# A change to a kernel

A Trainium2 kernel in raw Bass. Each change is traced through the code before it is run; then its result is given, and at the end why.

## The inputs

From the reference program:

~~~python
kernel_name = 'mk_perceiver_d4_seqx_r8_e424c1'
~~~

The reference program's inputs, by name, type and shape:

~~~text
x: float32 [2, 128, 256]
ctx_2048: float32 [2, 2048, 256]
mask_BxS2_ik0: int32 [2, 2048]
mask_Bx1xSxS_fk0: float32 [2, 1, 128, 128]
mask_BxS2_ff1: float32 [2, 2048]
L0_xattn_Wq: float32 [256, 256]
L0_xattn_Wg: float32 [256, 256]
L0_xattn_bg: float32 [256]
L0_xattn_Wkv: float32 [512, 256]
L0_xattn_Wo: float32 [256, 256]
L0_attn_Wq: float32 [256, 256]
L0_attn_bq: float32 [256]
L0_attn_Wk: float32 [256, 256]
L0_attn_bk: float32 [256]
L0_attn_Wv: float32 [256, 256]
L0_attn_bv: float32 [256]
L0_attn_Wo: float32 [256, 256]
L0_attn_bo: float32 [256]
L0_ffn_W1: float32 [1024, 256]
L0_ffn_W2: float32 [256, 1024]
L0_ffn_W3: float32 [1024, 256]
L1_xattn_Wq: float32 [256, 256]
L1_xattn_bq: float32 [256]
L1_xattn_Wk: float32 [256, 256]
L1_xattn_bk: float32 [256]
L1_xattn_Wv: float32 [256, 256]
L1_xattn_bv: float32 [256]
L1_xattn_Wo: float32 [256, 256]
L1_xattn_bo: float32 [256]
L1_xattn_ln_gamma: float32 [256]
L1_xattn_ln_beta: float32 [256]
L1_xattn_residual_scale: float32 []
L1_attn_w_qkv: float32 [256, 6144]
L1_attn_w_o: float32 [2048, 256]
L1_ffn_weight: float32 [256, 256]
L1_ffn_norm_weight: float32 [256]
L2_xattn_Wq: float32 [256, 256]
L2_xattn_Wk: float32 [256, 256]
L2_xattn_Wv: float32 [256, 256]
L2_xattn_Wo: float32 [256, 256]
L2_xattn_gate: float32 [1, 32, 1, 1]
L2_attn_wq_a: float32 [256, 64]
L2_attn_q_a_norm_w: float32 [64]
L2_attn_wq_b: float32 [64, 2048]
L2_attn_wkv_a: float32 [256, 128]
L2_attn_kv_a_norm_w: float32 [64]
L2_attn_wkv_b: float32 [64, 2048]
L2_attn_wo: float32 [1024, 256]
L2_ffn_W_up: float32 [1024, 256]
L2_ffn_b_up: float32 [1024]
L2_ffn_W_down: float32 [128, 1024]
L2_ffn_b_down: float32 [128]
L2_ffn_W_q: float32 [1024, 128]
L2_ffn_keys: float32 [8, 45, 2, 64]
L2_ffn_down_embed: float32 [2048, 128]
L2_ffn_up_embed: float32 [2048, 256]
L3_xattn_Wq: float32 [256, 256]
L3_xattn_bq: float32 [256]
L3_xattn_Wk: float32 [256, 256]
L3_xattn_bk: float32 [256]
L3_xattn_Wv: float32 [256, 256]
L3_xattn_bv: float32 [256]
L3_xattn_Wqf: float32 [64, 16]
L3_xattn_Wkf: float32 [64, 16]
L3_xattn_Wo: float32 [256, 256]
L3_xattn_bo: float32 [256]
L3_attn_Wq: float32 [256, 256]
L3_attn_Wk: float32 [256, 256]
L3_attn_Wv: float32 [256, 256]
L3_attn_Wo: float32 [256, 256]
L3_ffn_gate_w: float32 [256, 64]
L3_ffn_bias: float32 [64]
L3_ffn_w_gate: float32 [64, 256, 96]
L3_ffn_w_up: float32 [64, 256, 96]
L3_ffn_w_down: float32 [64, 96, 256]
L3_ffn_ws_gate: float32 [256, 96]
L3_ffn_ws_up: float32 [256, 96]
L3_ffn_ws_down: float32 [96, 256]
~~~

## The kernel

This version passes the check below. Parts that the changes do not touch are left out, as marked.

~~~python
from contextlib import ExitStack
import numpy as np
import concourse.bass as bass
from concourse import mybir
ALU = mybir.AluOpType
ACT = mybir.ActivationFunctionType
AX = mybir.AxisListType.X
F32 = mybir.dt.float32
BF16 = mybir.dt.bfloat16
I32 = mybir.dt.int32
U32 = mybir.dt.uint32
P = 128
B = 2
D = 256
KC = D // P
T = B * P
S2 = 2048
NT = S2 // P
# ... lines 19 to 76 left out
def tiles(w):
    k, n = w.shape[0] // P, w.shape[1]
    return w.reshape(k, P, n).transpose(1, 0, 2).reshape(P, k * n)
# ... lines 80 to 94 left out
        self.at, n = {}, 0
# ... lines 96 to 102 left out
class Layer:
# ... lines 104 to 108 left out
    def sb(self, name, shape, dt=F32):
        return self.stack.enter_context(self.nc.sbuf_tensor(f"{self.name}_{name}", shape, dt))
    def bank(self, name):
        return self.stack.enter_context(self.nc.psum_tensor(f"{self.name}_bank_{name}", [P, 512], F32))
    def banks(self, name, n):
        return self.stack.enter_context(self.nc.psum_tensor(f"{self.name}_banks_{name}", [P, n * 512], F32))
    def sem(self, name):
        s = self.nc.alloc_semaphore(f"{self.name}_{name}")
        self.sems.append(s)
        return s
# ... lines 119 to 134 left out
        self.eng, self.sem, self.n = eng, sem, 0
# ... lines 136 to 139 left out
class InvSqrt:
# ... lines 141 to 143 left out
        self.s_sum, self.s_out = L.sem(f"{name}_plus_eps_ready"), L.sem(f"{name}_inv_sqrt_ready")
    def vector(self, dve, value, eps):
        self.L.nc.vector.tensor_scalar(self.sum[:, :], value, eps, None, ALU.add).then_inc(self.s_sum, 1)
        dve.wait_ge(self.s_out, 1)
    def gpsimd(self, pool):
        pool.wait_ge(self.s_sum, 1)
        self.L.nc.gpsimd.tensor_tensor(self.out[:, :], self.sum[:, :], self.L.env.const("minus_half")[:, 0:self.n],
                                       ALU.pow).then_inc(self.s_out, 1)
class Head:
    def __init__(self, L, bank):
        self.L, self.bank = L, bank
# ... lines 155 to 179 left out
    def scalar(self, act):
        act.wait_ge(self.s_turn, 1)
        self.L.nc.scalar.activation(self.xT[:, :, :].rearrange("p k t -> p (k t)"), self.bank[:, :],
                                    ACT.Copy).then_inc(self.s_xT, 1)
def idle_products(L, bank, n):
    ident = L.env.const("ident")
    for _ in range(n):
        L.nc.tensor.matmul(bank[:, 0:P], ident, ident, start=True, stop=True)
def turn(L, pe, bank, src, s_src, count, s_done):
    nc, ident = L.nc, L.env.const("ident")
# ... lines 190 to 195 left out
class Tail:
    def __init__(self, L, y, bank_t, bank_o, wo, bias=None, ys=B):
        self.L, self.y, self.bank_t, self.bank_o, self.wo, self.bias, self.ys = L, y, bank_t, bank_o, wo, bias, ys
        self.yT = L.sb("yT", [P, KC, T])
        self.s_y = L.sem("y_ready")
        self.s_turn = L.sem("y_turned")
        self.s_yT = L.sem("yT_ready")
        self.s_out = L.sem("out_ready")
    def tensor(self, pe):
# ... lines 205 to 207 left out
        pe.wait_ge(self.s_yT, 1)
# ... lines 209 to 212 left out
        i.then_inc(self.s_out, 1)
    def scalar(self, act):
        act.wait_ge(self.s_turn, 1)
        self.L.nc.scalar.activation(self.yT[:, :, :].rearrange("p k t -> p (k t)"), self.bank_t[:, :],
                                    ACT.Copy).then_inc(self.s_yT, 1)
    def vector(self, dve, chain):
        nc, x = self.L.nc, self.L.env.x[:, :, :].rearrange("p b d -> p (b d)")
        dve.wait_ge(self.s_out, 1)
# ... lines 221 to 225 left out
def project_T(L, bank, w, xT, n_out=KC, cols=T):
# ... lines 227 to 238 left out
class LinearRead:
    VW = P + 1
    def __init__(self, L, banks, qf, y, ys_scale=None):
# ... lines 242 to 245 left out
        self.s_kvd, self.s_att = L.sem("kv_blocks_ready"), L.sem("attended")
# ... lines 247 to 256 left out
    def tensor(self, pe):
        for b in range(B):
# ... lines 259 to 262 left out
            i.then_inc(self.s_att, 1)
    def divide(self, dve, chain, b, eps):
        nc = self.L.nc
        dve.wait_ge(self.s_att, b + 1)
# ... lines 267 to 279 left out
def layer_L0X(env):
# ... lines 281 to 285 left out
    VW = LinearRead.VW
# ... lines 287 to 295 left out
    NB = 3
    kmin = L.sb("k_min", [P, NB, 2 * D])
    kexp = L.sb("k_exp", [P, NB, 2 * D])
    kf = L.sb("k_feature", [P, NB, 2 * D])
# ... lines 300 to 307 left out
    s_m, s_mT, s_sum = L.sem("moments_step"), L.sem("moments_copied"), L.sem("summary_done")
# ... lines 309 to 321 left out
    def _(pe):
# ... lines 323 to 334 left out
        def moments(i):
# ... lines 336 to 338 left out
            for u in range(2):
                n = 2 * t + u
                for d in range(KC):
                    m = nc.tensor.matmul(bank_m[b][:, d * D:(d + 1) * D], tokens[:, 4 * b + n // 4, n % 4, d * P:(d + 1) * P],
                                         kf[:, i % NB, u * D:(u + 1) * D], start=(n == 0 and d == 0), stop=(n == NT - 1),
                                         skip_group_check=True)
            m.then_inc(s_m, 1)
        def summary(b):
            pe.wait_ge(s_mT, b + 1)
            pe.wait_ge(s_ks, (b + 1) * NP)
            for c in range(KC):
                for d in range(KC):
                    nc.tensor.matmul(bank_s[b][:, c * VW:c * VW + P], mT[:, b, d, c * P:(c + 1) * P],
                                     wkv[:, d, D + c * P:D + (c + 1) * P], start=(c == 0 and d == 0), stop=(d == KC - 1),
                                     skip_group_check=True)
# ... lines 354 to 356 left out
            m.then_inc(s_sum, 1)
# ... lines 358 to 380 left out
    def _(act):
        L.begin(act)
        def exp_k(i):
            act.wait_ge(s_kmin, i + 1)
            if i >= NB:
                act.wait_ge(s_kf, i - NB + 1)
            nc.scalar.activation(kexp[:, i % NB, :], kmin[:, i % NB, :], ACT.Exp).then_inc(s_kexp, 1)
        def copy_moments(b):
            act.wait_ge(s_m, (b + 1) * NP)
            nc.scalar.activation(mT[:, b, :, :].rearrange("p k f -> p (k f)"), bank_m[b][:, :], ACT.Copy).then_inc(s_mT, 1)
# ... lines 391 to 403 left out
    def _(dve):
        L.begin(dve)
        chain = Chain(dve, s_chain)
        def k_min(i):
            dve.wait_ge(s_k, i + 1)
            if i >= NB:
                dve.wait_ge(s_kexp, i - NB + 1)
            nc.vector.tensor_scalar(kmin[:, i % NB, :], bank_k[i % 3][:, :], 0.0, None, ALU.min).then_inc(s_kmin, 1)
        def k_feature(i):
            b, t = pairs[i]
            dve.wait_ge(s_kexp, i + 1)
            if i >= NB:
                dve.wait_ge(s_m, i - NB + 1)
            nc.vector.scalar_tensor_tensor(out=kf[:, i % NB, :], in0=bank_k[i % 3][:, :], scalar=0.0,
                                           in1=kexp[:, i % NB, :], op0=ALU.max, op1=ALU.add).then_inc(s_kf, 1)
        def k_add(i):
            b, t = pairs[i]
            dve.wait_ge(s_kf, i + 1)
            if t == 0:
                nc.vector.tensor_copy(ksum[:, b, :], kf[:, i % NB, :]).then_inc(s_ks, 1)
            else:
                dve.wait_ge(s_ks, i)
                nc.vector.tensor_tensor(ksum[:, b, :], ksum[:, b, :], kf[:, i % NB, :], ALU.add).then_inc(s_ks, 1)
        def blocks(b):
            dve.wait_ge(s_sum, b + 1)
# ... lines 429 to 452 left out
        for b in range(B):
            chain(read.divide(dve, chain, b, 1e-6))
            nc.vector.tensor_tensor(y[:, b, :], y[:, b, :], gate[:, b, :], ALU.mult).then_inc(tail.s_y, 1)
# ... lines 456 to 461 left out
def layer_L0A(env):
    L = Layer(env, "L0A")
    nc, w = env.nc, env.weights("L0A")
    wq, wk, wv = (w(n).rearrange("p (k n) -> p k n", k=KC) for n in ("Wq", "Wk", "Wv"))
    VW = LinearRead.VW
# ... lines 467 to 471 left out
    qf, kf = L.sb("q_feature", [P, KC, T]), L.sb("k_feature", [P, B, D])
    vo = L.sb("v_ones", [P, B, KC, VW])
    read = LinearRead(L, bank_s, qf, y)
    s_chain, s_q, s_k, s_v, s_kv, s_sum = (L.sem(n) for n in
# ... lines 476 to 483 left out
    def _(pe):
# ... lines 485 to 489 left out
        project(L, bank_v, wv, head.xT).then_inc(s_v, 1)
        project_T(L, bank_q, wq, head.xT).then_inc(s_q, 1)
        pe.wait_ge(s_kv, 1)
        for b in range(B):
# ... lines 494 to 496 left out
            m.then_inc(s_sum, 1)
# ... lines 498 to 510 left out
    def _(dve):
# ... lines 512 to 532 left out
        for b in range(B):
            dve.wait_ge(s_sum, b + 1)
            read.blocks(dve, chain, b)
        for b in range(B):
            read.divide(dve, chain, b, 1e-6).then_inc(tail.s_y, 1)
# ... lines 538 to 544 left out
def layer_L0F(env):
    L = Layer(env, "L0F")
    nc, w = env.nc, env.weights("L0F")
    w1, w3 = (w(n).rearrange("p (k n) -> p k n", k=KC) for n in ("W1", "W3"))
# ... lines 549 to 645 left out
def layer_L1X(env):
    L = Layer(env, "L1X")
    nc, w = env.nc, env.weights("L1X")
    wq, wk, wv = (w(n).rearrange("p (k n) -> p k n", k=KC) for n in ("Wq", "Wk", "Wv"))
    NH, HD, CLIP = 16, 16, 50.0
    VW = HD + 1
    NPAIR = 3
# ... lines 653 to 660 left out
    kT = L.sb("kT", [P, B, KC, S2])
    vop = L.sb("v_ones", [P, NT, NH * VW + 32 - VW])
    vo = vop[:, :, 0:NH * VW].rearrange("p t (h e) -> p t h e", e=VW)
# ... lines 664 to 679 left out
    per = 2 * NT
# ... lines 681 to 691 left out
    def _(pe):
# ... lines 693 to 712 left out
        def scores(n):
# ... lines 714 to 716 left out
            for c in range(KC):
                for r in range(4):
                    lo, at = 32 * r, (r % 2) * 512 + c * 2 * P
# ... lines 720 to 740 left out
        def turn_read(b):
            pe.wait_ge(s_oc, b + 1)
            if b:
                pe.wait_ge(tail.s_y, b)
            for j in range(4):
                i = nc.tensor.transpose(bank_p[:, j * P:(j + 1) * P], oT[:, j * P:(j + 1) * P], env.const("ident"))
# ... lines 747 to 795 left out
    def _(act):
# ... lines 797 to 802 left out
        def copy_read(b):
# ... lines 804 to 806 left out
            nc.scalar.activation(oT[:, :], bank_o[:, :], ACT.Copy).then_inc(s_oc, 1)
# ... lines 808 to 828 left out
    def _(dve):
# ... lines 830 to 860 left out
        def divide(b):
# ... lines 862 to 865 left out
            nc.vector.tensor_tensor(y[:, b, :].rearrange("p (h e) -> p h e", h=NH), o[:, :, 0:HD],
                                    rden[:, b, :].unsqueeze(2).to_broadcast([P, NH, HD]), ALU.mult).then_inc(tail.s_y, 1)
# ... lines 868 to 881 left out
        dve.wait_ge(tail.s_out, 1)
# ... lines 883 to 901 left out
NG = 16 // HG
# ... lines 903 to 909 left out
def layer_L1A(env):
    L = Layer(env, "L1A")
    nc, w = env.nc, env.weights("L1A")
    SCALE = P ** -0.5
# ... lines 914 to 918 left out
    more = L.sb("groups", [P, NG - 1, 3 * HG * KC * P])
# ... lines 920 to 925 left out
    s_chain, s_qk, s_qkc, s_v, s_vc, s_s, s_nm, s_e, s_pn, s_c, s_val, s_out = (L.sem(n) for n in (
# ... lines 927 to 932 left out
        at = ((part * HG + h) * KC + k) * P
# ... lines 934 to 942 left out
    def _(pe):
# ... lines 944 to 996 left out
        i.then_inc(s_out, 1)
# ... lines 998 to 1003 left out
    def _(act):
        L.begin(act)
        def copy_group(g):
            for h in range(HG):
# ... lines 1008 to 1011 left out
                nc.scalar.activation(qk[:, g % 2, h, :], bank_qk[n % 2][:, :], ACT.Copy).then_inc(s_qkc, 1)
# ... lines 1013 to 1028 left out
    def _(dve):
# ... lines 1030 to 1065 left out
        dve.wait_ge(s_out, 1)
# ... lines 1067 to 1073 left out
def layer_L1F(env):
# ... lines 1075 to 1083 left out
    amax, row, top = L.sb("abs_max", [P, 1]), L.sb("max_row", [1, 1]), L.sb("max_all", [P, 1])
# ... lines 1085 to 1088 left out
    s_chain, s_wabs, s_wsum, s_ms, s_am, s_mT, s_row, s_top, s_xq, s_turn, s_xqT, s_wq, s_out = (L.sem(n) for n in (
# ... lines 1090 to 1098 left out
    def _(pe):
# ... lines 1100 to 1103 left out
        nc.tensor.transpose(bank_m[0:1, 0:P], amax[:, :], env.const("ident")).then_inc(s_mT, 1)
# ... lines 1105 to 1113 left out
        i.then_inc(s_out, 1)
# ... lines 1115 to 1121 left out
    def _(act):
# ... lines 1123 to 1126 left out
        nc.scalar.activation(xqT[:, :, :].rearrange("p k t -> p (k t)"), bank_x[:, :], ACT.Copy).then_inc(s_xqT, 1)
    @block.vector
    def _(dve):
# ... lines 1130 to 1164 left out
        dve.wait_ge(s_out, 1)
# ... lines 1166 to 1169 left out
class SmallAttention:
    G = 4
    LOWEST = float(np.finfo(np.float32).min)
    def __init__(self, L, width, bank_s, bank_t, bank_o, mask):
        self.L, self.w, self.HT, self.NH = L, width, P // width, D // width
        self.bank_s, self.bank_t, self.bank_o, self.mask = bank_s, bank_t, bank_o, mask
        self.per = self.NH // self.G
        self.qT, self.kT = L.sb("self_qT", [P, KC, T]), L.sb("self_kT", [P, KC, T])
        self.qd = L.sb("self_q_blocks", [P, KC, self.HT, P])
        self.vo = L.sb("self_v_ones", [P, B, self.NH, width + 1])
        self.e, self.pT = L.sb("self_exp", [P, 2, self.G, P]), L.sb("self_probsT", [P, 2, self.G * P])
        self.mx, self.inv = L.sb("self_max", [P, 2, self.G]), L.sb("self_inv_den", [P, self.NH])
        self.s_qd, self.s_s, self.s_free, self.s_d, self.s_e, self.s_t, self.s_pT, self.s_o, self.s_y = (L.sem(n) for n in (
# ... lines 1183 to 1208 left out
                i = nc.tensor.transpose(self.bank_t[m % 2][:, h * P:(h + 1) * P], self.e[:, m % 2, h, :], self.L.env.const("ident"))
# ... lines 1210 to 1227 left out
    def scalar(self, act, b):
        nc = self.L.nc
        def copy(m):
# ... lines 1231 to 1233 left out
            nc.scalar.activation(self.pT[:, m % 2, :], self.bank_t[m % 2][:, :], ACT.Copy).then_inc(self.s_pT, 1)
# ... lines 1235 to 1279 left out
def layer_L2X(env):
    L = Layer(env, "L2X")
    nc, w = env.nc, env.weights("L2X")
    wq, wk, wkp, wv = (w(n).rearrange("p (k n) -> p k n", k=KC) for n in ("Wq", "Wk", "Wkp", "Wv"))
    NH, HD, NC, NG = 32, 8, 3, 4
    TRIO = 3 * P
    VW, SCALE = HD + 1, HD ** -0.5
# ... lines 1287 to 1296 left out
    kT = L.sb("self_kT", [P, NC, B, P])
# ... lines 1298 to 1320 left out
    (s_chain, s_set, s_mask, s_tg, s_qkv, s_qro, s_kro, s_svc, s_qr, s_kr, s_qt, s_kt, s_qml, s_qm, s_kTc, s_ck, s_ckc, s_cv, s_cvc,
     s_ss, s_st, s_sd, s_se, s_sturn, s_spT, s_so, s_soc, s_f, s_ft, s_mx, s_mt, s_qx, s_p, s_e, s_o, s_oc, s_sot, s_ot,
     s_sy, s_y) = (L.sem(n) for n in names)
# ... lines 1324 to 1339 left out
    before = [NG * sum(sets[:s]) for s in range(NSTG + 1)]
# ... lines 1341 to 1357 left out
    at = {}
# ... lines 1359 to 1377 left out
    def _(pe):
        L.begin(pe)
        turns = Turns()
        ident = env.const("ident")
# ... lines 1382 to 1480 left out
        project(L, turns.take(pe, s_svc, 1), wv, head.xT).then_inc(s_qkv, 1)
# ... lines 1482 to 1546 left out
        pe.wait_ge(s_y, NSTG)
# ... lines 1548 to 1556 left out
    def _(act):
# ... lines 1558 to 1563 left out
        def context_v(b, j):
# ... lines 1565 to 1568 left out
            nc.scalar.activation(cv[:, 2 * j:2 * j + 2, :, 0:HD],
                                 bank_of(s_cvc, n)[:, :].rearrange("p (t h e) -> p t h e", t=2, h=NH),
                                 ACT.Copy).then_inc(s_cvc, 1)
# ... lines 1572 to 1582 left out
        def self_copy(n):
# ... lines 1584 to 1587 left out
            nc.scalar.activation(spT[:, 0:wd], bank_of(s_spT, n + 1)[:, 0:wd], ACT.Copy).then_inc(s_spT, 1)
        def self_copy_read(n):
# ... lines 1590 to 1594 left out
            nc.scalar.activation(soT[0:wd, g, :], bank_of(s_soc, n + 1)[0:wd, 0:P], ACT.Copy).then_inc(s_soc, 1)
        def copy_read(s):
# ... lines 1597 to 1599 left out
            nc.scalar.activation(oT[:, 0:width(s)], bank_o[:, 0:width(s)], ACT.Copy).then_inc(s_oc, 1)
# ... lines 1601 to 1608 left out
        nc.scalar.activation(sv[:, :, :, 0:HD], bank_of(s_svc, 1)[:, :].rearrange("p (b h e) -> p b h e", b=B, h=NH),
                             ACT.Copy).then_inc(s_svc, 1)
# ... lines 1611 to 1615 left out
        for n, c in enumerate(TURN_C):
            act.wait_ge(s_kt, n + 1)
            nc.scalar.activation(kT[:, c, :, :].rearrange("p b t -> p (b t)"), bank_of(s_kTc, n + 1)[:, 0:T],
                                 ACT.Copy).then_inc(s_kTc, 1)
# ... lines 1620 to 1653 left out
    def _(dve):
        L.begin(dve)
        chain = Chain(dve, s_chain)
        def rope(dst, src, turned, s_roped, s_done):
# ... lines 1658 to 1667 left out
            for g0, g1, n, lo in ((0, 8, 24, 0), (8, 12, 16, 192)):
                hi = lo + (g1 - g0) * n
                nc.vector.tensor_tensor(into[:, :, g0:g1, 8:8 + n], src[:, :, lo:hi].rearrange("p b (g n) -> p b g n", n=n),
                                        tmp[:, :, lo:hi].rearrange("p b (g n) -> p b g n", n=n), ALU.add).then_inc(s_done, 1)
# ... lines 1672 to 1686 left out
        def divide(s):
# ... lines 1688 to 1703 left out
            nc.vector.tensor_tensor(ya[:, 0:cols].rearrange("p (g j e) -> p g j e", g=NG, e=HD), o[:, :, :, 0:HD],
                                    iv.unsqueeze(3).to_broadcast([P, NG, nh, HD]), ALU.mult).then_inc(s_y, 1)
            dve.wait_ge(s_y, s + 1)
            i = nc.vector.tensor_tensor(yc, yc, ya[:, 0:cols], ALU.add)
            if s % NC == NC - 1:
                i.then_inc(tail.s_y, 1)
                dve.wait_ge(tail.s_y, b + 1)
# ... lines 1711 to 1774 left out
FD, VW3 = 64, 17
L3X = Fields([("Wq", KC * D), ("Wk", KC * D), ("Wv", KC * D), ("Wo", KC * D), ("Wqf", 8 * FD), ("Wkf", 8 * FD),
              ("bq", KC), ("bk", KC), ("bv_pairs", 8 * VW3), ("bo", D)])
def pack_L3X(i):
    p = "L3_xattn_"
    wqf = block_diag(i[p + "Wqf"].T, 8).reshape(P, 2, 4, FD).transpose(0, 2, 1, 3).reshape(P, 8 * FD)
    bv = np.asarray(i[p + "bv"]).reshape(2, 2, 4, 16)
    bv = np.concatenate([bv, np.zeros((2, 2, 4, 1), bv.dtype)], 3).transpose(1, 0, 2, 3).reshape(2, 1, 8 * VW3)
    return [tiles(i[p + "Wq"].T), tiles(i[p + "Wk"].T), tiles(i[p + "Wv"].T), tiles(i[p + "Wo"].T),
            wqf, block_diag(i[p + "Wkf"].T, 8), per_channel(i[p + "bq"]), per_channel(i[p + "bk"]),
            np.broadcast_to(bv, (2, 64, 8 * VW3)).reshape(P, 8 * VW3), every_row(i[p + "bo"])]
EXTRA_L3X = {"L3X_mask": lambda i: i["mask_BxS2_ff1"].reshape(B * NT, P).T}
NK, RH, TOP, EMB = 45, 8, 8, P + D
L2F = Fields([("Wup", KC * HID), ("bup", HC), ("Wdown", HC * P), ("bdown", 1), ("bdown_row", P), ("Wq", 2 * RH * 64),
              ("keys", RH * 2 * NK)])
def pack_L2F(i):
    p = "L2_ffn_"
# ... lines 1792 to 1796 left out
    return [tiles(i[p + "W_up"].T), per_channel(i[p + "b_up"]), tiles(i[p + "W_down"].T), per_channel(i[p + "b_down"]),
            every_row(i[p + "b_down"]), tiles(i[p + "W_q"].T), keys.reshape(P, RH * 2 * NK)]
EXTRA_L2F = {"L2F_embed": lambda i: np.concatenate([i["L2_ffn_down_embed"], i["L2_ffn_up_embed"]], 1)}
def layer_L2F(env):
# ... lines 1801 to 1803 left out
    pair = [L.banks(f"pair{j}", 2) for j in range(2)]
    (bank_p0, bank_p1), (bank_x, bank_h) = ([pr[:, j * 512:(j + 1) * 512] for j in range(2)] for pr in pair)
    bank_k = L.bank("keys")
    bank_s = [L.bank(f"sim{j}") for j in range(3)]
    bank_v, bank_kv = bank_s[2], bank_s[0:2]
    bank_e1 = bank_kv[1]
# ... lines 1810 to 1845 left out
    M = Layer(env, "L3X")
    env.layers_begun -= 1
    w3 = env.weights("L3X")
    NH, VW, NPAIR = 16, VW3, 8
    wq3, wk3, wv3 = (w3(n).rearrange("p (k n) -> p k n", k=KC) for n in ("Wq", "Wk", "Wv"))
    mask = M.sb("mask", [P, B * NT])
    kT = M.sb("kT", [P, 2, KC, 512])
    NB = 3
    kf, vo = M.sb("k_features", [P, NB, NPAIR, 2, FD]), M.sb("v_ones", [P, NB, NH * VW])
    kvb = M.sb("kv_with_bias", [P, NPAIR, 2, VW])
    qf = sim[:, :, :, :, :].rearrange("p b u h k -> p (b u h k)")[:, 0:NPAIR * P].rearrange("p (j t) -> p j t", j=NPAIR)
    beside_pairs = pairs[:, :, :, :, :].rearrange("p b h x y -> p (b h x y)")
    y, qT3 = beside_pairs[:, 0:D], beside_pairs[:, D:2 * D].rearrange("p (k t) -> p k t", k=KC)
    kvm = beside_pairs[:, 2 * D:2 * D + 16 * VW].rearrange("p (j u e) -> p j u e", j=NPAIR, u=2)
    yT = M.sb("yT", [P, KC, P])
    z3 = M.sb("z", [P, NH])
    rstd3 = [InvSqrt(M, f"ln_var{b}", 1) for b in range(B)]
    names = ("dve_chain", "mask_loaded", "buffers_set", "normed", "xn_turned", "xT_ready", "q_done", "q_copied", "qf_done", "qf_copied",
             "k_done", "k_copied", "features_done", "features_ready", "v_done", "v_ready", "summary_step",
             "kv_blocks_ready", "attended", "y_ready", "y_turned", "yT_ready", "out_ready", "x0_ready")
    (s_chain3, s_mask, s_set, s_norm3, s_turn3, s_xT3, s_q3, s_q3c, s_qf, s_qfc, s_k, s_kc, s_f, s_fc, s_v, s_vc, s_sum,
     s_kvm, s_att, s_y, s_yt, s_yT, s_out, s_x0) = (M.sem(n) for n in names)
    steps = [(b, t) for b in range(B) for t in range(NT)]
    FRONT, FINISH = 2, 25
    block = env.block
    @block.sync
    def _(sp):
        L.begin(sp)
        env.load_weights(sp, "L3X")
        sp.dma_start(mask[:, :], env.dram["L3X_mask"]).then_inc(s_mask, 16)
        sp.wait_ge(s_simc, 5)
# ... lines 1877 to 1879 left out
    def _(pe):
        L.begin(pe)
        ident = env.const("ident")
        def turned(bank, at, src, b):
            for k in range(KC):
                i = nc.tensor.transpose(bank[:, at + k * P:at + (k + 1) * P], src[:, b, k * P:(k + 1) * P], ident)
# ... lines 1886 to 1903 left out
        def queries(b, js, bank):
            for n, j in enumerate(js):
                i = nc.tensor.matmul(bank[:, n * P:(n + 1) * P], w("Wq")[:, j * P:(j + 1) * P], hT[:, b * P:(b + 1) * P],
# ... lines 1907 to 1956 left out
        def keys(n):
            b, q = divmod(n, 4)
# ... lines 1959 to 1968 left out
        def features(n):
            b, t = steps[n]
            if t % 4 == 0:
                pe.wait_ge(s_kc, 2 * (n // 4 + 1))
            if n == 0:
                pe.wait_ge(s_qc, 3)
            if n == 1:
                pe.wait_ge(s_hnc, 1)
            if n >= 2:
                pe.wait_ge(s_fc, n - 1)
            for c in range(KC):
                for r in range(2):
                    lo, at = 64 * r, r * 512 + c * 4 * FD
                    i = nc.tensor.matmul(pair[n % 2][:, at:at + 4 * FD],
                                         kT[lo:lo + 64, (n // 4) % 2, c, (t % 4) * P:(t % 4 + 1) * P],
                                         w3("Wkf")[lo:lo + 64, r * 4 * FD:(r + 1) * 4 * FD], start=True, stop=True)
                    if c == KC - 1:
                        i.then_inc(s_f, 1)
        def values(n):
            b, t = steps[n]
            if n == 0:
                pe.wait_ge(s_simc, 3)
            else:
                pe.wait_ge(s_vc, n)
            for k in range(KC):
                i = nc.tensor.matmul(bank_v[:, 0:D], env.ctx(k, b, t), wv3[:, k, :], start=(k == 0), stop=(k == KC - 1))
            i.then_inc(s_v, 1)
        def summary(n):
            b, t = steps[n]
            pe.wait_ge(s_fc, n + 1)
            pe.wait_ge(s_vc, n + 1)
            if n == NT:
                pe.wait_ge(s_hnc, B)
            vp = vo[:, n % NB, :].rearrange("p (a u c e) -> p a u c e", a=2, u=2, c=4)
            for j in range(NPAIR):
                c, ct = divmod(j, 4)
                i = nc.tensor.matmul(bank_kv[b][:, j * 2 * VW:(j + 1) * 2 * VW], kf[:, n % NB, j, :, :].rearrange("p r f -> p (r f)"),
                                     vp[:, c, :, ct, :], start=(t == 0 and j == 0), stop=(t == NT - 1), skip_group_check=True)
            i.then_inc(s_sum, 1)
        def finish(b, n, bank_t, bank_q, bank_f, bank_o):
            if n == 0:
                pe.wait_ge(s_norm3, b + 1)
                turned(bank_t, 0, xn, b).then_inc(s_turn3, 1)
            if n == 1:
                pe.wait_ge(s_xT3, b + 1)
                for c in range(KC):
                    for k in range(KC):
# ... lines 2016 to 2018 left out
            if n in (2, 3):
# ... lines 2020 to 2023 left out
                for j in range(4):
                    i = nc.tensor.matmul(bank_f[half][:, j * P:(j + 1) * P], w3("Wqf")[:, j * P:(j + 1) * P],
                                         qT3[:, half, :], start=True, stop=True)
                i.then_inc(s_qf, 1)
            if n == 4:
                pe.wait_ge(s_kvm, b + 1)
                pe.wait_ge(s_qfc, 2 * (b + 1))
                for j in range(NPAIR):
                    i = nc.tensor.matmul(bank_kv[b][:, j * 2 * VW:(j + 1) * 2 * VW], qf[:, j, :],
                                         kvm[:, j, :, :].rearrange("p u e -> p (u e)"), start=True, stop=True)
                i.then_inc(s_att, 1)
            if n == 5:
                pe.wait_ge(s_y, b + 1)
                for k in range(KC):
                    i = nc.tensor.transpose(bank_t[:, k * P:(k + 1) * P], y[:, k * P:(k + 1) * P], ident)
                i.then_inc(s_yt, 1)
            if n == 6:
                pe.wait_ge(s_yT, b + 1)
                for k in range(KC):
                    i = nc.tensor.matmul(bank_o[:, D:2 * D], yT[:, k, :], w3("Wo")[:, k * D:(k + 1) * D],
                                         start=(k == 0), stop=(k == KC - 1))
                i.then_inc(s_out, 1)
        env.wait_weights(pe, "L3X")
        keys(0)
        for n in range(len(steps)):
            features(n)
            values(n)
            if n % 4 == 0 and n // 4 + 1 < len(steps) // 4:
                keys(n // 4 + 1)
            if n:
                summary(n - 1)
            front(n - FRONT)
            if n == FINISH:
                pe.wait_ge(s_kc, 2 * (len(steps) // 4))
            if n - FINISH < 5:
                finish(0, n - FINISH, bank_k, bank_k, (bank_k, bank_k), bank_k)
        summary(len(steps) - 1)
        pe.wait_ge(s_fc, len(steps))
        idle_products(M, bank_v, 10)
        finish(1, 0, bank_k, bank_k, None, bank_k)
        finish(1, 1, bank_k, bank_k, None, bank_k)
        finish(0, 5, bank_kv[0], None, None, None)
        finish(1, 2, None, None, (bank_p0, bank_p1), None)
        finish(1, 3, None, None, (bank_p0, bank_p1), None)
        finish(0, 6, None, None, None, bank_kv[0])
        finish(1, 4, None, None, None, None)
        idle_products(M, bank_v, 4)
        finish(1, 5, bank_k, None, None, None)
        idle_products(M, bank_v, 4)
        finish(1, 6, None, None, None, bank_k)
    @block.gpsimd
    def _(pool):
        L.begin(pool)
        nc.gpsimd.memset(vo[:, :, :], 1.0).then_inc(s_set, 1)
# ... lines 2078 to 2080 left out
        def exp_z(m):
            _, lo, hi = pieces[m]
            pool.wait_ge(s_z, m + 1)
            nc.gpsimd.tensor_tensor(ze[:, m % 3, lo:hi], per_e[:, lo:hi], zz[:, m % 3, lo:hi], ALU.pow).then_inc(s_ze, 1)
        def exp_soft(part):
            b, lo, hi = parts[part]
            pool.wait_ge(s_sh, part + 1)
            many = soft[:, b, lo:hi, :].rearrange("p h k -> p (h k)")
            nc.gpsimd.tensor_tensor(many, per_e[:, 0:(hi - lo) * TOP], many, ALU.pow).then_inc(s_se, 1)
# ... lines 2090 to 2119 left out
    def _(act):
        L.begin(act)
        def copy_turned(b, s, bank, s_out):
            act.wait_ge(s, b + 1)
            nc.scalar.activation(xT[:, :, b * P:(b + 1) * P], bank[:, 0:KC * P].rearrange("p (k t) -> p k t", k=KC),
                                 ACT.Copy).then_inc(s_out, 1)
# ... lines 2126 to 2128 left out
        def copy_queries(b, js, bank, count):
            act.wait_ge(s_q, count)
            nc.scalar.activation(qT[b][:, js, :], bank.rearrange("p (j t) -> p j t", t=P), ACT.Copy).then_inc(s_qc, 1)
        def copy_similarities(out, bank, count):
            act.wait_ge(s_sim, count)
            nc.scalar.activation(out, bank, ACT.Copy).then_inc(s_simc, 1)
# ... lines 2135 to 2147 left out
        for j, bank in enumerate((bank_k, bank_e1)):
# ... lines 2149 to 2160 left out
                copy_queries(1, slice(4 * (n - 1), 4 * n), bank_e1[:, 0:4 * P], n + 3)
            if n in (3, 4):
                copy_similarities(sim[:, 1, n - 3, :, :].rearrange("p h k -> p (h k)"), bank_e1[:, 0:RH * NK], n + 1)
        def copy_keys(n):
            for c in range(KC):
                act.wait_ge(s_k, 2 * n + c + 1)
                if n >= 2:
                    act.wait_ge(s_f, 8 * (n - 1))
                nc.scalar.activation(kT[:, n % 2, c, :], bank_k[:, :], ACT.Identity, bias=w3("bk")[:, c:c + 1]).then_inc(s_kc, 1)
        def finish(b, n, bank_t, bank_q, bank_f):
            if n == 0:
                copy_turned(b, s_turn3, bank_t, s_xT3)
            if n == 1:
                act.wait_ge(s_q3, b + 1)
                for c in range(KC):
                    i = nc.scalar.activation(qT3[:, c, :], bank_q[:, D + c * P:D + (c + 1) * P], ACT.Identity, bias=w3("bq")[:, c:c + 1])
                i.then_inc(s_q3c, 1)
# ... lines 2178 to 2181 left out
            if n == 5:
                act.wait_ge(s_yt, b + 1)
                nc.scalar.activation(yT[:, :, :].rearrange("p k t -> p (k t)"), bank_t[:, 0:KC * P], ACT.Copy).then_inc(s_yT, 1)
# ... lines 2185 to 2188 left out
        for n in range(len(steps)):
            act.wait_ge(s_f, 2 * n + 2)
            if n >= NB:
                act.wait_ge(s_sum, n - NB + 1)
            nc.scalar.activation(kf[:, n % NB, :, :, :].rearrange("p j r f -> p r j f"),
                                 pair[n % 2][:, :].rearrange("p (r j f) -> p r j f", r=2, j=NPAIR), ACT.Relu).then_inc(s_fc, 1)
            vh = vo[:, n % NB, 0:NH * VW].rearrange("p (h e) -> p h e", h=NH)
            nc.scalar.activation(vh[:, :, 16], env.const("ones")[:, 0:NH], ACT.Copy, scale=mask[:, n:n + 1])
            act.wait_ge(s_v, n + 1)
            nc.scalar.activation(vh[:, :, 0:16], bank_v[:, 0:D].rearrange("p (h e) -> p h e", h=NH), ACT.Copy,
                                 scale=mask[:, n:n + 1]).then_inc(s_vc, 1)
            if n == 0:
                act.wait_ge(s_sh, 2)
                nc.scalar.activation(soft[:, 0, :, :], soft[:, 0, :, :], ACT.Exp, scale=-1.0).then_inc(s_se, 1)
            if n % 4 == 0 and n // 4 + 1 < len(steps) // 4:
                copy_keys(n // 4 + 1)
            front(n - FRONT)
            if n - FINISH < 5:
                finish(0, n - FINISH, bank_k, bank_k, (bank_k, bank_k))
        finish(1, 0, bank_k, None, None)
        finish(1, 1, None, bank_k, None)
        finish(0, 5, bank_kv[0], None, None)
        finish(1, 2, None, None, (bank_p0, bank_p1))
        finish(1, 3, None, None, (bank_p0, bank_p1))
        finish(1, 5, bank_k, None, None)
    @block.vector
    def _(dve):
        L.begin(dve)
        chain = Chain(dve, s_chain)
        head.vector(dve, chain)
        env.wait_weights(dve, "L2F")
        for j, bank in enumerate((bank_p0, bank_p1)):
            dve.wait_ge(s_up, j + 1)
            nc.vector.tensor_tensor(g[0][:, j, :].rearrange("p (m t) -> p m t", m=4), bank.rearrange("p (m t) -> p m t", m=4),
                                    w("bup")[:, 4 * j:4 * j + 4].unsqueeze(2).to_broadcast([P, 4, P]), ALU.add).then_inc(s_pre0, 1)
        def hidden(b):
            for j in range(JOBS):
                dve.wait_ge(s_ue, JOBS * b + j + 1)
# ... lines 2227 to 2233 left out
        def choose(b, lo, hi, copied):
            hs, of, m = range(lo, hi), slice(lo, hi), hi - lo
# ... lines 2236 to 2272 left out
        def normalise(b, lo, hi, count):
            dve.wait_ge(s_se, count)
            of = slice(lo, hi)
            chain(nc.vector.tensor_reduce(ssum[:, b, of], soft[:, b, of, :], AX, ALU.add))
            chain(nc.vector.reciprocal(ssum[:, b, of], ssum[:, b, of]))
            chain(nc.vector.tensor_tensor(soft[:, b, of, :], soft[:, b, of, :], ssum[:, b, of].unsqueeze(2).to_broadcast([P, hi - lo, TOP]),
                                          ALU.mult))
        def products(m):
            n, lo, hi = pieces[m]
            b, h = chunks[n]
            r = ring[n]
            if lo:
                dve.wait_ge(s_last, 16 * (hi - lo))
            else:
                dve.wait_ge(s_rows[r], 16 * (TOP * ring[0:n].count(r) + hi))
            down = rows[:, r, lo:hi, 0:P]
            chain(nc.vector.tensor_tensor(down, down, hn[:, b, :].unsqueeze(1).to_broadcast([P, hi - lo, P]), ALU.mult))
            chain(nc.vector.tensor_reduce(zz[:, m % 3, lo:hi], down, AX, ALU.add))
            nc.vector.tensor_tensor(zz[:, m % 3, lo:hi], zz[:, m % 3, lo:hi], soft[:, b, h, lo:hi], ALU.mult).then_inc(s_z, 1)
        def weighted_sum(m):
            n, lo, hi = pieces[m]
# ... lines 2294 to 2296 left out
            chain(nc.vector.tensor_scalar(ze[:, m % 3, lo:hi], ze[:, m % 3, lo:hi], 1.0, None, ALU.add))
            chain(nc.vector.reciprocal(ze[:, m % 3, lo:hi], ze[:, m % 3, lo:hi]))
            dve.wait_ge(s_z, m + 1)
            chain(nc.vector.tensor_tensor(wt[:, m % 3, lo:hi], zz[:, m % 3, lo:hi], ze[:, m % 3, lo:hi], ALU.mult))
            for k in range(lo, hi):
# ... lines 2302 to 2308 left out
        def moments3(b):
            chain3(nc.vector.bn_stats(head.stats[:, b, :], env.x[:, b, :]))
            chain3(nc.vector.bn_aggr(head.mv[:, b, :], head.stats[:, b, :]))
            nc.vector.tensor_scalar(rstd3[b].sum[:, :], head.mv[:, b, 1:2], LN_EPS, None, ALU.add).then_inc(rstd3[b].s_sum, 1)
        def norm3(b):
            dve.wait_ge(rstd3[b].s_out, 1)
            nc.vector.tensor_scalar(xn[:, b, :], env.x[:, b, :], head.mv[:, b, 0:1], rstd3[b].out[:, 0:1],
                                    ALU.subtract, ALU.mult).then_inc(s_norm3, 1)
            chain3(nc.vector.tensor_tensor(env.x[:, b, :], env.x[:, b, :], w3("bo"), ALU.add))
        def kv_blocks(b):
            dve.wait_ge(s_sum, NT * (b + 1))
            t = bank_kv[b][:, 0:NH * VW].rearrange("p (j u e) -> p j u e", j=NPAIR, u=2)
            four = [P, NPAIR, 2, VW]
            chain3(nc.vector.tensor_tensor(
                kvb[:, :, :, :], t[:, :, :, 16:17].to_broadcast(four),
                w3("bv_pairs").rearrange("p (j e) -> p j e", j=NPAIR).unsqueeze(2).to_broadcast(four), ALU.mult))
            chain3(nc.vector.tensor_tensor(kvb[:, :, :, :], kvb[:, :, :, :], t, ALU.add))
            nc.vector.tensor_tensor(
                kvm[:, :, :, :], kvb[:, :, :, :],
                env.const("pair64").rearrange("p (u e) -> p u e", u=2).unsqueeze(1).to_broadcast(four), ALU.mult).then_inc(s_kvm, 1)
        def divided(b):
            dve.wait_ge(s_att, b + 1)
            o = bank_kv[b][:, 0:NH * VW].rearrange("p (h e) -> p h e", h=NH)
# ... lines 2332 to 2339 left out
            i.then_inc(s_y, 1)
        def add_out(b, bank_o):
            dve.wait_ge(s_out, b + 1)
            nc.vector.tensor_tensor(env.x[:, b, :], env.x[:, b, :], bank_o[:, D:2 * D], ALU.add).then_inc(
                env.s_layer if b == B - 1 else s_x0, 1)
# ... lines 2345 to 2373 left out
        add_out(0, bank_kv[0])
        divided(1)
        add_out(1, bank_k)
    M.stack.close()
    L.sems += M.sems
    L.close()
NH2, LAT, ROT = 16, 64, 32
L2A = Fields([("Wa", KC * 3 * LAT), ("norm", 2 * LAT), ("Wq_and_kv", NH2 * P), ("Wqs", NH2 * LAT), ("Wo", 8 * D),
# ... lines 2382 to 2385 left out
    one, cos, sin = np.ones((64, P), np.float32), np.concatenate([cy.T, cy.T], 0), np.concatenate([-sy.T, sy.T], 0)
# ... lines 2387 to 2389 left out
def pack_L2A(i):
# ... lines 2391 to 2393 left out
    qb = i[p + "wq_b"].reshape(LAT, NH2, 2 * LAT)
# ... lines 2395 to 2398 left out
    kvb = i[p + "wkv_b"].reshape(LAT, NH2, 2 * LAT)
    kv = np.concatenate([kvb[:, :, :LAT].reshape(LAT, NH2 * LAT), kvb[:, :, LAT:].reshape(LAT, NH2 * LAT)], 1)
    return [tiles(wa), every_row(np.concatenate([i[p + "q_a_norm_w"], i[p + "kv_a_norm_w"]])),
            np.concatenate([q.reshape(LAT, NH2 * P), kv], 0), full(qs.reshape(LAT, NH2 * LAT)), tiles(i[p + "wo"]), *rope_rows()]
def layer_L2A(env):
# ... lines 2404 to 2406 left out
    G = 4
# ... lines 2408 to 2416 left out
    qT, kT = L.sb("qT", [P, NH2, T]), L.sb("kT", [P, NH2, T])
# ... lines 2418 to 2427 left out
    (s_chain, s_la, s_sq, s_n, s_nt, s_lT, s_kr, s_v, s_vc, s_k, s_kc, s_q, s_qs, s_qc, s_qn, s_s, s_nm, s_e, s_pn, s_t, s_pT,
     s_o, s_oc, s_out) = (L.sem(n) for n in names)
# ... lines 2430 to 2442 left out
    def _(pe):
# ... lines 2444 to 2488 left out
                i = nc.tensor.transpose(bank_t[:, u * P:(u + 1) * P], pn[:, n % 2, u, :], env.const("ident"))
            i.then_inc(s_t, 1)
        def read(n):
# ... lines 2492 to 2495 left out
            for u in range(G):
                h, lo = g * G + u, (u % 2) * LAT
# ... lines 2498 to 2501 left out
        def out_part(n):
# ... lines 2503 to 2505 left out
                i = nc.tensor.matmul(bank_y[:, b * D:(b + 1) * D], oT[:, j, b * P:(b + 1) * P], w("Wo")[:, j * D:(j + 1) * D],
                                     start=(n == 0 and j == 0), stop=(j == NH2 // 2 - 1), skip_group_check=True)
            if n == NU - 1:
                i.then_inc(s_out, 1)
# ... lines 2510 to 2516 left out
            nc.tensor.transpose(bank_o[:, b * P:(b + 1) * P], n3[:, b, 0:P], env.const("ident"))
            i = nc.tensor.transpose(bank_o[:, T + b * P:T + (b + 1) * P], n3[:, b, P:2 * P], env.const("ident"))
# ... lines 2519 to 2544 left out
    def _(act):
        L.begin(act)
        def spread_rope(half):
            for u in range(2):
                lo = LAT * (1 - u)
                nc.scalar.activation(kT[lo:lo + LAT, 8 * half + u:8 * half + 8:2, :],
                                     bank_o[lo:lo + LAT, T:2 * T].unsqueeze(1).to_broadcast([LAT, 4, T]),
                                     ACT.Copy).then_inc(s_kr, 1)
        def copy_k(j):
            act.wait_ge(s_k, j + 1)
            for u in range(2):
                nc.scalar.activation(kT[LAT * u:LAT * (u + 1), 2 * j + u, :], bank_k[LAT * u:LAT * (u + 1), 0:T],
                                     ACT.Copy).then_inc(s_kc, 1)
        def copy(n):
# ... lines 2559 to 2561 left out
            nc.scalar.activation(pT[:, n % 2, :], bank_t[:, :], ACT.Copy).then_inc(s_pT, 1)
# ... lines 2563 to 2568 left out
        nc.scalar.activation(lT[:, :], bank_o[:, 0:T], ACT.Copy).then_inc(s_lT, 1)
# ... lines 2570 to 2589 left out
    def _(dve):
# ... lines 2591 to 2597 left out
        nc.vector.tensor_scalar(inv.sum[:, :], ms[:, :, :].rearrange("p b m -> p (b m)"), 1.0 / LAT, 1e-6,
                                ALU.mult, ALU.add).then_inc(inv.s_sum, 1)
# ... lines 2600 to 2608 left out
        dve.wait_ge(inv.s_out, 1)
# ... lines 2610 to 2663 left out
        dve.wait_ge(s_out, 1)
# ... lines 2665 to 2670 left out
def layer_L3A(env):
    L = Layer(env, "L3A")
    nc, w = env.nc, env.weights("L3A")
    wq, wk, wv = (w(n).rearrange("p (k n) -> p k n", k=KC) for n in ("Wq", "Wk", "Wv"))
# ... lines 2675 to 2679 left out
    at = SmallAttention(L, 16, bank_s, bank_t, bank_o, lambda b: env.const("causal"))
# ... lines 2681 to 2688 left out
    def _(pe):
# ... lines 2690 to 2695 left out
        project(L, bank_v, wv, head.xT).then_inc(s_v, 1)
# ... lines 2697 to 2708 left out
    def _(act):
# ... lines 2710 to 2712 left out
        nc.scalar.activation(at.kT[:, :, :].rearrange("p c t -> p (c t)"), bank_t[1][:, :], ACT.Copy).then_inc(s_kc, 1)
# ... lines 2714 to 2717 left out
    def _(dve):
# ... lines 2719 to 2726 left out
        nc.vector.tensor_copy(at.vo[:, :, :, 0:16], bank_v[:, :].rearrange("p (b h e) -> p b h e", b=B, h=16)).then_inc(s_vc, 1)
        for b in range(B):
# ... lines 2729 to 2732 left out
            at.finish(dve, chain, b, y).then_inc(tail.s_y, 1)
# ... lines 2734 to 2738 left out
PER = 4
NPAIR, SEAT = PER // 2, 64
# ... lines 2741 to 2756 left out
def layer_L3F(env):
# ... lines 2758 to 2766 left out
    sc, sb, t64 = L.sb("scores", [P, B, NEXP]), L.sb("biased", [P, B, NEXP]), L.sb("masked", [P, B, NEXP])
# ... lines 2768 to 2771 left out
    NB = 3
# ... lines 2773 to 2784 left out
    (s_chain, s_r, s_re, s_sel, s_rank, s_clear, s_here, s_share, s_ga, s_xg, s_gu, s_e, s_a, s_h, s_t, s_hT, s_st, s_sT, s_o, s_eo,
     s_ys, s_y) = (L.sem(n) for n in names)
# ... lines 2787 to 2797 left out
    def _(pe):
        L.begin(pe)
        ident = env.const("ident")
# ... lines 2801 to 2851 left out
        def add_job(j):
# ... lines 2853 to 2858 left out
            i.then_inc(s_y, 1)
# ... lines 2860 to 2871 left out
            i = nc.tensor.matmul(o, env.const("before"), sel[:, b, :], start=True, stop=(b == 0))
# ... lines 2873 to 2878 left out
        for b in range(B):
            i = nc.tensor.matmul(bank_y[:, b * D:(b + 1) * D], hT[:, b * P:(b + 1) * P], w("s_down"), start=(b == 0), stop=False,
                                 skip_group_check=True)
# ... lines 2882 to 2905 left out
    def _(act):
# ... lines 2907 to 2913 left out
        def copy_hidden(n):
# ... lines 2915 to 2919 left out
            nc.scalar.activation(hT[0:FE, :], bank_x[0:FE, 0:NPAIR * P], ACT.Copy).then_inc(s_hT, 1)
        def copy_gathered(j):
# ... lines 2922 to 2924 left out
            nc.scalar.activation(xg[:, j % 2, :, :, 0:CAP],
                                 bank_ga[:, 0:KC * PER * CAP].rearrange("p (k e s) -> p k e s", k=KC, e=PER),
                                 ACT.Copy).then_inc(s_xg, 1)
        def copy_share(j):
            act.wait_ge(s_st, j + 1)
            if j:
                act.wait_ge(s_y, j)
            nc.scalar.activation(shareT[:, :, :, :].rearrange("p m b t -> p (m b t)"), bank_r[:, :], ACT.Copy).then_inc(s_sT, 1)
# ... lines 2933 to 2946 left out
    def _(dve):
# ... lines 2948 to 2983 left out
        def seats(j):
            if j >= NB:
                dve.wait_ge(s_ga, j - NB + 1)
                dve.wait_ge(s_share, j - NB + 1)
# ... lines 2988 to 2991 left out
        def shares(j):
            if j >= NB:
                dve.wait_ge(s_st, j - NB + 1)
# ... lines 2995 to 2999 left out
        def copy_rows(j):
            dve.wait_ge(s_o, j + 1)
            if j:
                dve.wait_ge(s_y, j)
            nc.vector.tensor_copy(eo[:, :, :].rearrange("p m d -> p (m d)"), bank_o[:, 0:NPAIR * D]).then_inc(s_eo, 1)
# ... lines 3005 to 3036 left out
        dve.wait_ge(s_y, NJOB)
# ... lines 3038 to 3048 left out
class Env:
    def __init__(self, nc, stack, dram, const_fields):
# ... lines 3051 to 3058 left out
        self.s_out = stack.enter_context(nc.semaphore("out_stored"))
# ... lines 3060 to 3090 left out
def build(nc, dram, out):
    cf = Fields([(n, a.shape[1]) for n, a in constants().items()])
    with ExitStack() as stack:
# ... lines 3094 to 3105 left out
        with nc.Block("layers") as block:
# ... lines 3107 to 3111 left out
            def _(sp):
                sp.wait_ge(env.s_layer, env.layers_begun)
                sp.dma_start(out.rearrange("b p d -> p b d"), env.x[:, :, :]).then_inc(env.s_out, 16)
                sp.wait_ge(env.s_out, 16)
# ... lines 3116 to 3138 left out
~~~

## The check

Each version is built for the chip and then run in the instruction-level simulator with its race detector on. The run must end, and the outputs must be finite and agree with the reference within bounds. A version can fail by a data race, a semaphore race, a deadlock, NaN or inf, wrong values, a read of memory that it has not written, or a refusal by the build. The simulator fills memory that was never written with NaN and refuses most reads of bytes that still belong to an earlier tile.

## Change 1, to the kernel above

~~~diff
--- before.py
+++ after.py
@@ -1977,12 +1977,12 @@
             if n >= 2:
                 pe.wait_ge(s_fc, n - 1)
             for c in range(KC):
-                for r in range(2):
-                    lo, at = 64 * r, r * 512 + c * 4 * FD
-                    i = nc.tensor.matmul(pair[n % 2][:, at:at + 4 * FD],
-                                         kT[lo:lo + 64, (n // 4) % 2, c, (t % 4) * P:(t % 4 + 1) * P],
-                                         w3("Wkf")[lo:lo + 64, r * 4 * FD:(r + 1) * 4 * FD], start=True, stop=True)
-                    if c == KC - 1:
+                for q in range(4):
+                    lo, at = 32 * q, q // 2 * 512 + c * 4 * FD + q % 2 * 2 * FD
+                    i = nc.tensor.matmul(pair[n % 2][:, at:at + 2 * FD],
+                                         kT[lo:lo + 32, (n // 4) % 2, c, (t % 4) * P:(t % 4 + 1) * P],
+                                         w3("Wkf")[lo:lo + 32, q * 2 * FD:(q + 1) * 2 * FD], start=True, stop=True)
+                    if c == KC - 1 and q % 2:
                         i.then_inc(s_f, 1)
         def values(n):
             b, t = steps[n]
~~~

### Trace

1. The diff has one hunk, in the PE `features(n)`. The loop `for r in range(2)` over 64-row operands becomes `for q in range(4)` over 32-row operands. Output width falls from `4 * FD` = 256 to `2 * FD` = 128 columns of `pair[n % 2]`. The stationary operand is `kT[lo:lo + 32, ...]`, the moving one `w3("Wkf")[lo:lo + 32, ...]`. The `s_f` increment condition gains `and q % 2`. No buffer or semaphore is added.

2. Are the values still right? `block_diag(i[p + "Wkf"].T, 8)` fills [128, 512]: head h has rows 16h to 16h+15 and columns 64h to 64h+63. For q=0, rows 0-31 hold heads 0 and 1, columns 0-127, and the slice `q * 2 * FD` is 0:128. For q=3, rows 96-127 hold heads 6 and 7, columns 384-511, and the slice is 384:512. The products dropped from the old 64-row form multiply only the zero blocks. The values agree.

3. Does each result land in its old place? With c=0, q=0,1,2,3 gives `at` = 0, 128, 512, 640. With c=1 it gives 256, 384, 768, 896. The old starts were 0 and 512, then 256 and 768, each 256 wide, with the second two heads at +128. The union covers 0-1023 once, no output crosses a 512-column bank, and the activation's view `"p (r j f) -> p r j f"` reads the same layout.

4. Does the count on `s_f` change? Only c=1 with q=1 and q=3 increments, so two per step. After n=0 the value is 2, after n=16 it is 34, after n=31 it is 64. ACT waits `act.wait_ge(s_f, 2 * n + 2)`, giving 2, 34 and 64. `copy_keys(n)` waits 8*(n-1): for n=2 that is 8, the four steps of the first quarter. Matmuls complete in program order, so the increment at q=3 covers all eight. No deadlock follows.

5. Operand rules: start partitions 0, 32, 64, 96 are legal row-tile positions, both operands begin at the same partition, and fp32 output is 128 columns inside one bank. All rows of `kT` are written by `copy_keys` before `pe.wait_ge(s_kc, ...)`, and `Wkf` is covered by `env.wait_weights(pe, "L3X")`. No unwritten byte is newly read.

6. Does `start=True` at q=1 damage q=0? It clears the written bits of the bank but not its data, as the Trainium skill's PSUM page states. Nothing later adds to q=0's columns; the c=1 products use disjoint columns and overwrite. No value is lost by the flags.

7. Can two TensorE writes meet in a bank? Old step n=0, c=0: rows 0-63 write bank 0 of `pair[0]` (`at` = 0) and rows 64-127 write bank 1 (`at` = 512). Each row tile had its own bank. For c=1 the row tile in rows 0-63 returns to bank 0, the same tile as its earlier writer.

8. New step n=0, c=0: q=0 uses rows 0-31 and writes bank 0, columns 0-127. q=1 uses rows 32-63 and writes bank 0, columns 128-255. Both outputs span all 128 partitions, hence the same four quadrants. q=2 and q=3 repeat this in bank 1. Disjoint columns do not help, since the bank is the unit.

9. Does anything order q=0 against q=1? The inner loop has no wait, and neither c=0 matmul increments a semaphore. The Trainium skill's TensorE page says matmuls on distinct row groups run concurrently, starting about 4 ns apart; completing in program order does not make them disjoint in time. The PSUM page says different row tiles may not access one PSUM bank at the same time, and software must prevent it. It measured an error at four or more fp32 columns; here there are 128.

10. The middle step n=16 uses `pair[0]` and the last, n=31, uses `pair[1]`, with the same pairing each time. `pe.wait_ge(s_fc, n - 1)` protects reuse against the ACT reader, and says nothing about q=0 beside q=1 of the same step. Reader waits remain sound: ACT reads after both increments.

11. Weighing: arithmetic, layout, counts and legality close. The unordered bank sharing between row tiles 0/1 and 2/3 is present in every step and first met at `features(0)`. The remaining doubt is whether the detector models collisions between two writes of the same engine. The forecast is a PSUM bank conflict reported at the q=1 matmul.

Verdict before the run: it fails with a data race (chance of passing: 19 in 100).

### Result

The version failed with a data race.

~~~text
PsumBankConflict: PSUM bank conflict (core 0): PE WRITE(L2F_banks_pair0) and the earlier PE WRITE(L2F_banks_pair0) both use PSUM bank 0, partitions 0-31, and nothing orders them: the earlier instruction is PE instruction #3702 and engine PE is only synchronized with PE instructions through #3701. PSUM collision: two Tensor Engine matmuls from different row tiles (stationary operands at SBUF partitions 0 and 32, tiling mode 32x128) write the same PSUM bank quadrant (partitions 0-127 and 0-127) without ordering. The PE array runs different row tiles of one tiling mode concurrently; on trn2 this is NRT error 1004 (PSUM_COLLISION) at 4 or more fp32 columns per matmul and silently wrong sums at 1-2 columns.
Prior Instruction I-9106 :  PE Matmult wait:S[L2F_q_copied]>=3 out=[dt.float32@L2F_banks_pair0_set:[[1024, 128], [1, 128]]] in=[dt.float32@slot1_set+2560:[[7680, 32], [1, 128]], dt.float32@L3X_kT_set:[[2048, 32], [1, 128]]] start_tensor_calc=True stop_tensor_calc=True tile_size=(32, 128) tile_position=(0, 0) 
Current Instruction I-9107 :  PE Matmult out=[dt.float32@L2F_banks_pair0_set+128:[[1024, 128], [1, 128]]] in=[dt.float32@slot1_set+248448:[[7680, 32], [1, 128]], dt.float32@L3X_kT_set+65536:[[2048, 32], [1, 128]]] start_tensor_calc=True stop_tensor_calc=True tile_size=(32, 128) tile_position=(32, 0) 
~~~

## Trying a fix

Steps 8 and 9 found it: I-9106 is q=0 (SBUF partition 0, columns 0-127) and I-9107 is q=1 (partition 32, output +128), both in bank 0 of `L2F_banks_pair0`; PE is synchronized only through #3701, not #3702. Even and odd q need a completion wait between them, in both banks.

~~~diff
--- before.py
+++ after.py
@@ -1977,12 +1977,14 @@
             if n >= 2:
                 pe.wait_ge(s_fc, n - 1)
-            for c in range(KC):
-                for q in range(4):
-                    lo, at = 32 * q, q // 2 * 512 + c * 4 * FD + q % 2 * 2 * FD
-                    i = nc.tensor.matmul(pair[n % 2][:, at:at + 2 * FD],
-                                         kT[lo:lo + 32, (n // 4) % 2, c, (t % 4) * P:(t % 4 + 1) * P],
-                                         w3("Wkf")[lo:lo + 32, q * 2 * FD:(q + 1) * 2 * FD], start=True, stop=True)
-                    if c == KC - 1 and q % 2:
-                        i.then_inc(s_f, 1)
+            for odd in range(2):
+                if odd:
+                    pe.wait_ge(s_f, 2 * n + 1)
+                for c in range(KC):
+                    for q in (odd, odd + 2):
+                        lo, at = 32 * q, q // 2 * 512 + c * 4 * FD + odd * 2 * FD
+                        i = nc.tensor.matmul(pair[n % 2][:, at:at + 2 * FD],
+                                             kT[lo:lo + 32, (n // 4) % 2, c, (t % 4) * P:(t % 4 + 1) * P],
+                                             w3("Wkf")[lo:lo + 32, q * 2 * FD:(q + 1) * 2 * FD], start=True, stop=True)
+                i.then_inc(s_f, 1)
         def values(n):
             b, t = steps[n]
~~~

Within each half, q and q+2 use separate banks. The last even matmul raises `s_f` to 2n+1, PE waits for it, and the last odd one raises it to 2n+2, so ACT's printed counts stay valid. Columns and values are unchanged. The risk is that one increment per half must cover both row tiles through in-order completion; the message's single PE instruction count supports that. Unprinted uses of `s_f` are a small doubt. Chance of passing: 87 in 100.

The patched version passed the check.

The run confirms that the wait at `2 * n + 1` orders the odd q matmuls behind the even ones in both banks, and that one increment per half satisfies the check. The patched version was not run on a chip. The patch cures the fault and keeps the 32-row slices. It gives up the overlap of even with odd q, also across banks (q = 1 beside q = 2), which the bank rule alone does not demand.

## Why change 1 failed

The deciding rule is in the Trainium skill's PSUM and TensorE pages: different row tiles of one tiling mode run concurrently and must not write one bank quadrant unordered. Disjoint columns do not excuse it.

Before the change, `for r in range(2)` with `r * 512` gave each 64-row tile a bank to itself, so no wait was needed between them.

A chip would be harmed, by the error that the PSUM page measured. This kernel on a chip is not run.

The trace in hindsight. The real cause was reached. Steps 8 and 9 decided it. Recounted: the `at` values of step 3 and the `s_f` counts of step 4 hold, and the patched version keeps both. Step 2 rested on the left-out body of `block_diag`, and step 5 on the left-out wait helper; neither bears on the failure. The result settles the doubt left in step 11: the detector does compare two TensorE writes from different row tiles. The failing run stopped before the values of steps 2 and 3 could be compared; the patched version passed with the same slices and columns, which supports both.

To carry over. When a matmul's contraction rows are split into smaller row tiles, list for each tile its start partition and its output bank, and check that no two different row tiles of one tiling mode write one bank quadrant without a wait or an explicit drain between them, even at disjoint columns.
